# Two cross-attention layers, each with feed-forward, the second a mixture of experts

A Trainium2 kernel in raw Bass, and a series of changes to it. Each change is traced through the code, then its result is given.

The kernel programs each engine's instruction stream by hand: PE does matmuls and transposes into the eight banks of `ps`, ACT copies and exponentiates out of PSUM, DVE does normalization, quantization and residual sums, and Pool takes part of the elementwise work. Layer 0 is a cosine-weighted cross-attention followed by a quantized gated feed-forward; layer 1 is a multi-head cross-attention, run as `unit` per head and token half, followed by a top-two mixture of experts. Large operands are split into a high and a low part so that PE can use `fp32r` products. Ordering between engines comes from named semaphores: a producer adds to a count with `then_inc`, usually 1 and 16 for a DMA, and a consumer waits for the running count. Many dependences between two instructions of one engine are also held by a count, through `link` or a named semaphore.

## The inputs

The reference program's inputs, by name, type and shape:

~~~text
x: float32 [8, 128, 128]
ctx_768: float32 [8, 128, 96]
L0_xattn_Wv: float32 [64, 128]
L0_xattn_bv: float32 [64]
L0_xattn_Wt: float32 [64, 96]
L0_xattn_bt: float32 [64]
L0_ffn_w_gate: float32 [384, 128]
L0_ffn_w_up: float32 [384, 128]
L0_ffn_w_down: float32 [128, 384]
L1_xattn_Wq: float32 [128, 1024]
L1_xattn_Wk: float32 [96, 1024]
L1_xattn_Wv: float32 [96, 1024]
L1_xattn_Wout: float32 [1024, 128]
L1_xattn_bout: float32 [128]
L1_ffn_gate_w: float32 [128, 8]
L1_ffn_gate_b: float32 [8]
L1_ffn_w1: float32 [8, 128, 512]
L1_ffn_b1: float32 [8, 512]
L1_ffn_w2: float32 [8, 512, 128]
L1_ffn_b2: float32 [8, 128]
~~~

## The kernel

This version passes the check below. Parts that the changes do not touch are left out, as marked.

~~~python
import concourse.bass as bass
from concourse import mybir
from contextlib import ExitStack
def xattn_ffn_two_layers(nc, x, ctx_768, L0_xattn_Wv, L0_xattn_bv, L0_xattn_Wt, L0_xattn_bt, L0_ffn_w_gate,
                         L0_ffn_w_up, L0_ffn_w_down, L1_xattn_Wq, L1_xattn_Wk, L1_xattn_Wv, L1_xattn_Wout,
                         L1_xattn_bout, L1_ffn_gate_w, L1_ffn_gate_b, L1_ffn_w1, L1_ffn_b1, L1_ffn_w2,
                         L1_ffn_b2, out):
    fp32, fp32r, u32 = mybir.dt.float32, mybir.dt.float32r, mybir.dt.uint32
    ALU, ACT, AX = mybir.AluOpType, mybir.ActivationFunctionType, mybir.AxisListType
    P = 128
    NB, S, D = x.shape
    C = ctx_768.shape[2]
    T = NB * S
    HALF = T // 2
    CH = NB // 2
    HD = L0_xattn_Wv.shape[0]
    FC0 = L0_ffn_w_gate.shape[0] // P
    BLK = 32
    NBLK = D // BLK
    NH = L1_xattn_Wq.shape[1] // P
    DH = P
    NE, _, F1 = L1_ffn_w1.shape
    FC1 = F1 // P
    assert S == P and D == P and T == 1024 and NH % 2 == 0 and NE % 2 == 0
    LN_EPS = 1e-5
    COS_EPS = 1e-8
    RNORM_MAX = 1e30
    QMAX = 32767.0
    SCALE_MIN = 1e-12
    WMAX = 7.0
    MAGIC = 1.5 * 2.0 ** 23
    MAGIC16 = MAGIC * 2.0 ** -16
    SIG_TOP = 65535.0 / 65536.0
    SM_SCALE = 1.5 * DH ** -0.5
    E1 = 2.718281828459045
    es = ExitStack()
    with es:
        def sb(name, shape, dt=fp32):
            return es.enter_context(nc.sbuf_tensor(name, shape, dt))
        def sem(name):
            return es.enter_context(nc.semaphore(name))
# ... lines 42 to 57 left out
        CW = C + 1
# ... lines 59 to 70 left out
        NWB = 3 * FC0 * NBLK
# ... lines 72 to 80 left out
        BW = D + 1
# ... lines 82 to 87 left out
        Z = sb("Z", [P, C + CH], fp32r)
        rsum = sb("rsum", [P, 2, CH])
        O = sb("O", [C + 1, 2, HALF])
        P_hi = sb("P_hi", [P, NB, HALF], fp32r)
        P_lo = sb("P_lo", [P, NB, HALF], fp32r)
        R = sb("R", [P, 9 * T])
# ... lines 94 to 117 left out
        E = R[:, 0:NB * HALF].rearrange("p (n t) -> p n t", n=NB)
# ... lines 119 to 131 left out
        gates_dram = nc.dram_tensor("gates_dram", [NE, T], fp32).ap()
        ps = es.enter_context(nc.psum_tensor("ps", [P, 8, HALF], fp32))
        def chunks(bank, n=CH):
            return ps[:, bank, 0:n * P].rearrange("p (b d) -> p b d", b=n)
# ... lines 136 to 173 left out
        LAG = 3
        MAX_AT = [1, 1, 2, 1, 2, 1, 0, 0]
        FIRST_MAX_BANKS = (2, 3, 5, 7)
        Z_AT = 6
        O_AT = 3
        Y_AT = 5
        assert sum(MAX_AT) == 2 * CH and len(MAX_AT) == NB and LAG <= O_AT < Y_AT
        HI_DVE = (0, 2, 4, 6)
        LO_DVE = (3, 7)
        HI_ACT = tuple(t for t in range(NB) if t not in HI_DVE)
        LO_POOL = tuple(t for t in range(NB) if t not in LO_DVE)
        NT = 2 * FC1
        HID_HI_DVE = (0, 2, 4, 6)
        HID_LO_POOL = (1, 5)
        HID_LO_DVE = tuple(s for s in range(NT) if s not in HID_LO_POOL)
        assert NT == NB
        def hid_split(e, s):
            if s in HID_LO_POOL:
                return hid_lo_pool, len(HID_LO_POOL) * e + HID_LO_POOL.index(s) + 1
            return hid_lo_dve, len(HID_LO_DVE) * e + HID_LO_DVE.index(s) + 1
        @block.sync
        def _(sp):
            def load(dst, src, s):
                sp.dma_start(dst, src).then_inc(s, 16)
# ... lines 198 to 230 left out
        def _(pool):
# ... lines 232 to 245 left out
            def rstd_pow(k):
                b = slice(0, NB) if k < 2 else slice((k % 2) * CH, (k % 2 + 1) * CH)
                pool.wait_ge(var_ready, k + 1)
                nc.gpsimd.tensor_tensor(out=rstd[:, b], in0=var_eps[:, b], in1=minus_half[:, b],
                                        op=ALU.pow).then_inc(rstd_ready, 1)
            def norm_pow(i):
                pool.wait_ge(nsq_ready, i + 1)
                nc.gpsimd.tensor_tensor(out=rn[:, i, :], in0=nsq[:, i, :], in1=minus_half[:, 0:NB],
                                        op=ALU.pow).then_inc(rn_pow, 1)
# ... lines 255 to 266 left out
            def stage_A(h, buf):
                src_hi = A_hi[:, bass.ds(h, 1), :].rearrange("p o c -> p (o c)").bitcast(fp32)
                src_lo = A_lo[:, bass.ds(h, 1), :].rearrange("p o c -> p (o c)").bitcast(fp32)
                nc.gpsimd.tensor_copy(Acur_hi[:, buf, :], src_hi)
                nc.gpsimd.tensor_copy(Acur_lo[:, buf, :], src_lo).then_inc(Acur_ready, 1)
            pool.wait_ge(A_lo_ready, 1)
            stage_A(0, 0)
            stage_A(1, 1)
            pool.wait_ge(b1T_ready, 1)
            pool.wait_ge(ld["w1"], 16)
            pool.wait_ge(ld["w2"], 16 * NE)
# ... lines 278 to 288 left out
            def exp_lo(u, t):
                n = NB * u + t
                if t in HI_DVE:
                    pool.wait_ge(p_hi_dve, len(HI_DVE) * u + HI_DVE.index(t) + 1)
                else:
                    pool.wait_ge(exp_ready, n + 1)
                nc.gpsimd.tensor_tensor(out=P_lo[:, t, :], in0=E[:, t, :], in1=P_hi[:, t, :].bitcast(fp32),
                                        op=ALU.subtract).then_inc(p_lo_pool, 1)
# ... lines 297 to 311 left out
            def hidden_lo(e, s):
                if s in HID_HI_DVE:
                    pool.wait_ge(hid_hi_dve, len(HID_HI_DVE) * e + HID_HI_DVE.index(s) + 1)
                else:
                    pool.wait_ge(hid_ready, NT * e + s + 1)
                nc.gpsimd.tensor_tensor(out=P_lo[:, s, :], in0=E[:, s, :], in1=P_hi[:, s, :].bitcast(fp32),
                                        op=ALU.subtract).then_inc(hid_lo_pool, 1)
            def w1_low(e, buf):
                pool.wait_ge(w1_hi_ready, e - 1)
                nc.gpsimd.tensor_tensor(out=w1_lo[:, buf, :], in0=w1[:, bass.ds(e, 1), :].rearrange("p o f -> p (o f)"),
                                        in1=w1_hi[:, buf, :].bitcast(fp32), op=ALU.subtract).then_inc(w1_lo_ready, 1)
            def w2_low(e, buf):
                pool.wait_ge(w2_hi_ready, e - 1)
                nc.gpsimd.tensor_tensor(out=w2_lo[:, buf, :],
                                        in0=w2[:, bass.ds(e, 1), :, :].rearrange("p o c d -> p (o c d)"),
                                        in1=w2_hi[:, buf, :].bitcast(fp32), op=ALU.subtract).then_inc(w2_lo_ready, 1)
            def add_term(e, hf, first=False):
                pool.wait_ge(term_ready, 2 * e + hf + 1)
                if first:
                    pool.wait_ge(moe_init, hf + 1)
                else:
                    pool.wait_ge(moe_added, 2 * e + hf - 1)
                c = slice(hf * HALF, (hf + 1) * HALF)
                nc.gpsimd.tensor_tensor(out=moeT[:, c], in0=term[:, c], in1=moeT[:, c], op=ALU.add
                                        ).then_inc(moe_added, 1)
            def expert(e, buf, last=False):
                if not last:
                    w1_low(e + 1, 1 - buf)
                for s in range(NT):
                    if s in HID_LO_POOL:
                        hidden_lo(e, s)
                    if s == 0:
                        add_term(e - 1, 0)
                    if s == FC1:
                        add_term(e - 1, 1)
                        if not last:
                            w2_low(e + 1, 1 - buf)
# ... lines 349 to 367 left out
        def _(pe):
            mm, tr = nc.tensor.matmul, nc.tensor.transpose
            def transpose_half(k, h, bank):
                for j in range(CH):
                    pe.wait_ge(xn_ready, NB * k + CH * h + j + 1)
                    i = tr(ps[:, bank, j * P:(j + 1) * P], xn[:, CH * h + j, :], ident[:, :])
                i.then_inc(xT_ps, 1)
            def keep_clock_up(bank, n):
                for _ in range(n):
                    mm(ps[:, bank, 0:P], ones[:, :], ones[:, :], start=True, stop=True)
# ... lines 378 to 386 left out
            tr(ps[0:C, 2, 0:HD], wt0[:, :], ident[0:HD, 0:HD])
            tr(ps[0:D, 2, HD:2 * HD], wv0[:, :], ident[0:HD, 0:HD]).then_inc(wT0_ps, 1)
            pe.wait_ge(wT0_ready, 1)
            for h in range(2):
# ... lines 391 to 395 left out
            def squared_norms(i, sq, bank):
                for b in range(NB):
                    j = mm(ps[:, bank, b:b + 1], sq[:, b * P:(b + 1) * P], ones[0:HD, 0:1],
                           start=True, stop=True)
                j.then_inc(nsq_ps, 1)
            keep_clock_up(7, 3)
            pe.wait_ge(t_ready, 2)
            for h in range(2):
                pe.wait_ge(xT_ready, h + 1)
                mm(ps[0:HD, 3 + h, :], wT0[:, 1, :], xnT[:, h * HALF:(h + 1) * HALF], start=True, stop=True
                   ).then_inc(v_ps, 1)
# ... lines 407 to 423 left out
            def head_transposes(h):
# ... lines 425 to 429 left out
                tr(ps[:, bank, D:D + C], wk[:, cols], ident[0:C, 0:C])
                tr(ps[:, bank, D + C:D + 2 * C], wv[:, cols], ident[0:C, 0:C]).then_inc(hT_ps, 1)
            def head_products(h):
                pe.wait_ge(hT_ready, h + 1)
# ... lines 434 to 446 left out
            pe.wait_ge(wq_ready, 1)
            pe.wait_ge(AB_ready, NH)
            for j in range(3 * FC0):
                w, c = j // FC0, j % FC0
                i = tr(ps[:, (3, 4, 2)[w], c * P:(c + 1) * P],
                       wf[:, w, c * NBLK:(c + 1) * NBLK, :].rearrange("p n k -> p (n k)"), ident[:, :])
                if c == FC0 - 1:
                    i.then_inc(wfT_ps, 1)
            pe.wait_ge(ld["small"], 80)
            tr(ps[:, 7, 0:NE * FC1], b1n[:, :], ident[0:NE * FC1, 0:NE * FC1]).then_inc(b1T_ps, 1)
            pe.wait_ge(b1T_ready, 1)
            def spread_max(k):
                pe.wait_ge(am_ready, k + 1)
                mm(ps[:, 7, 0:P], amax[:, k, 3:4].to_broadcast([P, P]), ident[:, :], start=True, stop=True
                   ).then_inc(amT_ps, 1)
            keep_clock_up(7, 8)
            spread_max(0)
            keep_clock_up(2, 6)
            pe.wait_ge(x_added, 1)
            for b in range(NB):
                if b % CH == 0:
                    pe.wait_ge(xq_ready, b // CH + 1)
                i = tr(ps[:, 5 + b // CH, (b % CH) * P:(b % CH + 1) * P], xn[:, b, :], ident[:, :])
                if b % CH == CH - 1:
                    i.then_inc(xT_ps, 1)
            for j in range(4 * FC0):
                w, c, h = j // (2 * FC0), j // 2 % FC0, j % 2
                if j < 2:
                    pe.wait_ge(xT_ready, 2 + h + 1)
                    pe.wait_ge(wfT_ready, j + 1)
                if j == 2:
                    pe.wait_ge(wfT_ready, 3)
                if j >= 5:
                    pe.wait_ge(raw_ready, j - 4)
                mm(ps[:, j % 5, :], wfT[:, w * FC0 + c, :], xnT[:, h * HALF:(h + 1) * HALF], start=True, stop=True
                   ).then_inc(raw_ps, 1)
                if j == 8:
                    spread_max(1)
            spread_max(2)
            spread_max(3)
            pe.wait_ge(raw_ready, 4 * FC0)
            keep_clock_up(4, 16)
            spread_max(4)
            keep_clock_up(4, 12)
            for b in range(NB):
                if b % CH == 0:
# ... lines 493 to 500 left out
            def project(head, f, hb):
# ... lines 502 to 506 left out
                mm(o, Acur_hi[:, hb, :], xnT_lo[:, cols], start=False, stop=False)
                mm(o, Acur_lo[:, hb, :], xnT_hi[:, cols], start=False, stop=True).then_inc(q_ps, 1)
            def max_tile(u, f, hb, n, first=False):
                qc, kh = n // 2, n % 2
# ... lines 511 to 519 left out
            def max_row(u):
                pe.wait_ge(z_ready, u + 1)
                for qc in range(CH):
                    i = mm(ps[0:C + 1, 7, qc * P:(qc + 1) * P], Z[:, qc:qc + C + 1], ident_r[:, :], start=True,
                           stop=True)
                i.then_inc(z_ps, 1)
# ... lines 526 to 544 left out
            def y_place(f, j):
                return ps[:, 4 + f, j * BW:(j + 1) * BW] if j < CH - 1 else ps[:, 6, 0:BW]
            def project_out(u, head, f):
                pe.wait_ge(o_ready, u + 1)
                for j in range(CH):
                    i = mm(y_place(f, j), O[:, f, j * P:(j + 1) * P], Bh[:, bass.ds(head, 1), :].rearrange("p o d -> p (o d)"),
                           start=True, stop=True)
                i.then_inc(y_ps, 1)
            def unit(u, head, f, hb, first=False, second=False, n_next=2):
                n_max = 0
                for t in range(NB):
                    score_tile(u, f, hb, t, first)
                    if t == 0 and n_next == 2:
                        pe.wait_ge(q_lo_ready, u + 2)
                        if not (first or second):
                            pe.wait_ge(y_added, u - 1)
                        project(head + 1, f, 1 - hb)
                    if t == LAG and first:
                        pe.wait_ge(bout_added, 1)
                    if t == LAG and not (first or second):
                        pe.wait_ge(y_added, u - 1)
                    for k in range(2):
                        if n_next >= 1 and k < MAX_AT[t]:
                            max_tile(u + 1, 1 - f, hb if f == 0 else 1 - hb, n_max)
                            n_max += 1
                        if k == 0 and t >= LAG:
                            output_chunk(u, f, t - LAG)
                        elif k == 0 and not first:
                            output_chunk(u - 1, 1 - f, t - LAG + NB)
                    if n_next >= 1 and t == Z_AT:
                        max_row(u + 1)
                    if t == Y_AT and not first:
                        if n_next == 2:
                            pe.wait_ge(q_lo_ready, u + 3)
                        project_out(u - 1, head if f == 1 else head - 1, 1 - f)
            transpose_half(2, 0, 0)
            pe.wait_ge(ctx_split, 2)
            pe.wait_ge(xT_lo_ready, 1)
            pe.wait_ge(x_added, 3)
            project(0, 0, 0)
            transpose_half(2, 1, 1)
# ... lines 586 to 603 left out
            def router():
                pe.wait_ge(xT_ready, 6)
                pe.wait_ge(xT_lo_ready, 3)
                for b in range(NB):
                    i = mm(ps[:, 7, b * NE:(b + 1) * NE], xnT[:, b * P:(b + 1) * P], gw[:, :], start=True, stop=True)
                i.then_inc(logit_ps, 1)
            def transpose_gates():
                pe.wait_ge(gates_ready, 1)
                for b in range(NB):
                    i = tr(ps[0:NE, 6 + b // CH, (b % CH) * P:(b % CH + 1) * P], gates[:, b, :], ident[:, :])
                i.then_inc(gT_ps, 1)
            def gate_bias():
                pe.wait_ge(gT_ready, 1)
                for h in range(2):
                    mm(ps[:, 6 + h, :], b2[:, :], gatesT[:, h * HALF:(h + 1) * HALF], start=True, stop=True
                       ).then_inc(b2_ps, 1)
# ... lines 620 to 633 left out
            def output_tile(e, buf, s, first=False, second=False):
# ... lines 635 to 638 left out
                if c == 0 and not (first or second):
                    pe.wait_ge(term_ready, 2 * (e - 2) + hf + 1)
                if c == 0 and second:
                    pe.wait_ge(moe_init, hf + 1)
                o, w = ps[:, 4 + 2 * buf + hf, :], slice(c * D, (c + 1) * D)
                mm(o, w2_hi[:, buf, w], P_hi[:, s, :], start=(c == 0), stop=False)
                mm(o, w2_lo[:, buf, w], P_hi[:, s, :], start=False, stop=False)
                mm(o, w2_hi[:, buf, w], P_lo[:, s, :], start=False, stop=(c == FC1 - 1)).then_inc(ey_ps, 1)
            def outputs(e, buf):
                for s in range(FC1):
                    hidden_tile(e, buf, s + FC1)
                    output_tile(e, buf, s)
                for s in range(FC1):
                    hidden_tile(e + 1, 1 - buf, s)
                    output_tile(e, buf, s + FC1)
# ... lines 654 to 698 left out
        def _(act):
            af, count = nc.scalar.activation, [0]
            def link(ins):
                count[0] += 1
                ins.then_inc(act_done, 1)
                act.wait_ge(act_done, count[0])
# ... lines 705 to 708 left out
            act.dma_start(wv, L1_xattn_Wv).then_inc(ld["watt"], 16)
            def cols(h):
                return slice(h * HALF, (h + 1) * HALF)
            act.wait_ge(const_ready, 1)
            af(ident_r[:, :], ident[:, :], ACT.Copy).then_inc(ident_r_ready, 1)
            for h in range(2):
                act.wait_ge(ctxT_ps, h + 1)
                af(ctxT[:, cols(h)], ps[0:C, h, :], ACT.Copy)
                af(ctxT_hi[0:C, cols(h)], ps[0:C, h, :], ACT.Copy).then_inc(ctxT_ready, 1)
            act.wait_ge(wT0_ps, 1)
            af(wT0[0:C, 0, :], ps[0:C, 2, 0:HD], ACT.Copy)
            af(wT0[:, 1, :], ps[:, 2, HD:2 * HD], ACT.Copy).then_inc(wT0_ready, 1)
            def with_bias(src_ps, bias, dst, dst_sq, ready):
                for h in range(2):
                    act.wait_ge(src_ps, h + 1)
                    af(dst[:, cols(h)], ps[0:HD, 3 + h, :], ACT.Identity, bias=bias[:, 0:1])
                    af(dst_sq[:, cols(h)], ps[0:HD, 3 + h, :], ACT.Square, bias=bias[:, 0:1]).then_inc(ready, 1)
            def evacuate_xT(k, bank, plain=True):
                for h in range(2):
                    act.wait_ge(xT_ps, 2 * k + h + 1)
                    af(xnT[:, cols(h)], ps[:, bank + h, :], ACT.Copy).then_inc(xT_ready, 1)
            with_bias(t_ps, bt0, tT, tsq, t_ready)
            evacuate_xT(0, 5)
            with_bias(v_ps, bv0, vT, vsq, v_ready)
            def keep_products(h):
                act.wait_ge(AB_ps, h + 1)
                bank = (2, 7)[h % 2]
                af(A32[:, h, :], ps[:, bank, 0:C], ACT.Copy)
                af(A_hi[:, h, :], ps[:, bank, 0:C], ACT.Copy)
                af(Bh[0:C, h, 0:D], ps[0:C, bank, P:P + D], ACT.Copy).then_inc(AB_ready, 1)
            for h in range(NH):
                act.wait_ge(hT_ps, h + 1)
                if h >= 2:
                    act.wait_ge(AB_ps, h - 1)
                af(hT[:, h % 2, :], ps[:, 3 + h % 2, 0:D + 2 * C], ACT.Copy).then_inc(hT_ready, 1)
                if h >= 1:
                    keep_products(h - 1)
            keep_products(NH - 1)
            for w in range(3):
                act.wait_ge(wfT_ps, w + 1)
                af(wfT[:, w * FC0:(w + 1) * FC0, :], chunks((3, 4, 2)[w], FC0), ACT.Copy).then_inc(wfT_ready, 1)
            act.wait_ge(b1T_ps, 1)
            af(b1T[:, :], ps[:, 7, 0:NE * FC1], ACT.Copy).then_inc(b1T_ready, 1)
            evacuate_xT(1, 5)
            for j in range(4 * FC0):
                act.wait_ge(raw_ps, j + 1)
                dst = (g_raw, u_raw)[j // (2 * FC0)]
                af(dst[:, j // 2 % FC0, cols(j % 2)], ps[:, j % 5, :], ACT.Copy).then_inc(raw_ready, 1)
            def first_quant_step(k, t):
                af(t, t, ACT.Identity, bias=magic[:, 0:1], scale=qs[:, k, 1:2]).then_inc(vq_ready, 1)
            act.wait_ge(A_lo_ready, 1)
            for c in range(FC0):
                act.wait_ge(ng_ready, c + 1)
                af(sig[:, c, :], g_raw[:, c, :], ACT.Sigmoid, scale=qs[:, 1, 0:1]).then_inc(sig_ready, 1)
            act.wait_ge(inv_ready, 1)
            for c in range(FC0):
                first_quant_step(2, u_raw[:, c, :])
            act.wait_ge(inv_ready, 2)
            for c in range(1, FC0):
                first_quant_step(3, sig[:, c, :])
            act.wait_ge(inv_ready, 3)
            first_quant_step(4, sig[:, :, cols(1)])
            def split_xT(k, h, bank):
                act.wait_ge(xT_ps, 2 * k + h + 1)
                af(xnT_hi[:, cols(h)], ps[:, bank, :], ACT.Copy).then_inc(xT_hi_ready, 1)
                if k == 3:
                    if h == 0:
                        act.wait_ge(xT_lo_ready, 3)
                    af(xnT[:, cols(h)], ps[:, bank, :], ACT.Copy).then_inc(xT_ready, 1)
            nc.scalar.preload_act_table(ACT.Exp)
            split_xT(2, 0, 0)
            def queries_hi(u, f, hb):
                act.wait_ge(q_ps, u + 1)
                af(qT_hi[0:C, hb, cols(f)], ps[0:C, 6, :], ACT.Copy).then_inc(q_hi_ready, 1)
            def max_row(u, f, hb):
                act.wait_ge(z_ps, u + 1)
                af(qT_hi[C:C + 1, hb, cols(f)], ps[C:C + 1, 7, :], ACT.Copy).then_inc(mrow_ready, 1)
            def take_output(u, f):
                act.wait_ge(pv_ps, NB * (u + 1))
                af(O[:, f, :], ps[0:CW, 4 + f, :], ACT.Copy).then_inc(o_ready, 1)
            def unit(u, f, hb, first=False, n_next=2):
                for t in range(NB):
                    act.wait_ge(st_ps, NB * u + t + 1)
                    if not first:
                        act.wait_ge(pv_ps, NB * (u - 1) + t + 1)
                    i = af(E[:, t, :], ps[:, t % 2, :], ACT.Exp, scale=SM_SCALE)
                    if t in HI_ACT:
                        i = af(P_hi[:, t, :], ps[:, t % 2, :], ACT.Exp, scale=SM_SCALE)
                    i.then_inc(exp_ready, 1)
                    if t == 1 and n_next == 2:
                        queries_hi(u + 2, f, 1 - hb)
                    if t == O_AT and not first:
                        take_output(u - 1, 1 - f)
                    if t == Z_AT and n_next >= 1:
                        max_row(u + 1, 1 - f, hb if f == 0 else 1 - hb)
# ... lines 804 to 839 left out
            for h in range(2):
                act.wait_ge(b2_ps, h + 1)
                af(moeT[:, cols(h)], ps[:, 6 + h, :], ACT.Copy).then_inc(moe_init, 1)
            for s in range(FC1 + 2, NT):
                hidden(1, 1, s)
# ... lines 845 to 849 left out
        def _(dve):
            v, count = nc.vector, [0]
            def link(ins):
                count[0] += 1
                ins.then_inc(dve_done, 1)
                dve.wait_ge(dve_done, count[0])
            def cols(h):
                return slice(h * HALF, (h + 1) * HALF)
            def chunk_stats(h):
                for b in range(h * CH, (h + 1) * CH):
                    i = v.bn_stats(bstat[:, b, :], xs[:, b, :])
                return i
            def layer_norm_stats(h=None):
                b0, b1 = (0, NB) if h is None else (h * CH, (h + 1) * CH)
                for b in range(b0, b1):
                    i = v.bn_aggr(mv[:, b, :], bstat[:, b, :])
                link(i)
                v.tensor_scalar(var_eps[:, b0:b1], mv[:, b0:b1, 1], LN_EPS, None, ALU.add).then_inc(var_ready, 1)
            def half(t, h):
                return t[:, h * CH:(h + 1) * CH, :]
            def layer_norm(k, h=None):
                dve.wait_ge(rstd_ready, k + 1 if h is None else 2 * k + h - 1)
                for b in range(NB) if h is None else range(h * CH, (h + 1) * CH):
                    i = v.tensor_scalar(xn[:, b, :], xs[:, b, :], mv[:, b, 0:1], rstd[:, b:b + 1], ALU.subtract,
                                        ALU.mult)
                    i.then_inc(xn_ready, 1)
# ... lines 876 to 894 left out
            def per_block(t):
                return t[:, :].rearrange("p (n o) -> p n o", o=1).to_broadcast([P, NWB, BLK])
            link(v.tensor_tensor(w3, w3, per_block(wf_rs), ALU.mult))
            link(v.tensor_scalar(w3, w3, WMAX, -WMAX - 1.0, ALU.min, ALU.max))
            link(v.tensor_scalar(w3, w3, MAGIC, MAGIC, ALU.add, ALU.subtract))
            v.tensor_tensor(w3, w3, per_block(wf_s), ALU.mult).then_inc(wq_ready, 1)
            def norms(i, bank):
                dve.wait_ge(nsq_ps, i + 1)
                v.tensor_copy(nsq[:, i, :], ps[:, bank, 0:NB]).then_inc(nsq_ready, 1)
            def clamp_norms(i):
                dve.wait_ge(rn_pow, i + 1)
                v.tensor_scalar(rn[:, i, :], rn[:, i, :], RNORM_MAX, None, ALU.min).then_inc(rn_ready, 1)
            norms(0, 2)
            norms(1, 7)
# ... lines 909 to 918 left out
            for h in range(2):
                dve.wait_ge(dots_ps, h + 1)
                i = v.tensor_tensor(half(cosr, h), chunks(5 + h), half(cosr, h), ALU.mult)
            i.then_inc(x_added, 1)
            dve.wait_ge(x_added, 1)
            for h in range(2):
                link(v.tensor_tensor(half(xs, h), half(xs, h), half(cosr, h), ALU.add))
                i = chunk_stats(h)
            link(i)
            def global_max(k):
                dve.wait_ge(amT_ps, k + 1)
                link(v.tensor_reduce(qs[:, k, 7:8], ps[:, 7, 0:P], AX.X, ALU.max))
            def quant_scale(k, unit):
                s_q = 1.0 / QMAX if unit is None else qs[:, k, 2:3]
                link(v.tensor_scalar(qs[:, k, 0:1], qs[:, k, 7:8], s_q, SCALE_MIN, ALU.mult, ALU.max))
                if unit is None:
                    return v.reciprocal(qs[:, k, 1:2], qs[:, k, 0:1])
                link(v.reciprocal(qs[:, k, 3:4], qs[:, k, 0:1]))
                return v.tensor_scalar(qs[:, k, 1:2], qs[:, k, 3:4], unit, None, ALU.mult)
            def unit_over_qmax(k, unit):
                return v.tensor_scalar(qs[:, k, 2:3], unit, 1.0 / QMAX, None, ALU.mult)
            def first_quant_step(k, t):
                return v.tensor_scalar(t, t, qs[:, k, 1:2], MAGIC, ALU.mult, ALU.add)
            def second_quant_step(t):
                return v.tensor_scalar(t, t, MAGIC, None, ALU.subtract)
            def part_max(k, c, src):
                return v.tensor_reduce(amax[:, k, c:c + 1], src, AX.X, ALU.max, apply_absolute_value=True)
            def join_max(k):
                v.tensor_reduce(amax[:, k, 3:4], amax[:, k, 0:3], AX.X, ALU.max).then_inc(am_ready, 1)
            layer_norm_stats()
            layer_norm(1)
            dve.wait_ge(xn_ready, 2 * NB)
            v.tensor_reduce(amax[:, 0, 3:4], xn[:, :, :], AX.XY, ALU.max, apply_absolute_value=True
                            ).then_inc(am_ready, 1)
            global_max(0)
            link(quant_scale(0, None))
            for h in range(2):
                link(first_quant_step(0, half(xn, h)))
                second_quant_step(half(xn, h)).then_inc(xq_ready, 1)
            sx = qs[:, 0, 0:1]
            unit_over_qmax(1, sx)
            unit_over_qmax(2, sx)
            for c in range(FC0):
                dve.wait_ge(raw_ready, 2 * (c + 1))
                i = part_max(1, c, g_raw[:, c, :])
            link(i)
            join_max(1)
            global_max(1)
            link(quant_scale(1, sx))
            for c in range(FC0):
                link(first_quant_step(1, g_raw[:, c, :]))
                second_quant_step(g_raw[:, c, :]).then_inc(ng_ready, 1)
            sg = qs[:, 1, 0:1]
            unit_over_qmax(3, sg)
            for c in range(FC0):
                dve.wait_ge(raw_ready, 2 * (FC0 + c + 1))
                i = part_max(2, c, u_raw[:, c, :])
            link(i)
            join_max(2)
            def times_sigmoid(c):
                dve.wait_ge(sig_ready, c + 1)
                link(v.tensor_scalar(sig[:, c, :], sig[:, c, :], SIG_TOP, MAGIC16, ALU.min, ALU.add))
                link(v.scalar_tensor_tensor(out=sig[:, c, :], in0=sig[:, c, :], scalar=MAGIC16, in1=g_raw[:, c, :],
                                            op0=ALU.subtract, op1=ALU.mult))
                return part_max(3, c, sig[:, c, :])
            times_sigmoid(0)
            global_max(2)
            quant_scale(2, sx).then_inc(inv_ready, 1)
            su = qs[:, 2, 0:1]
            for c in range(1, FC0):
                i = times_sigmoid(c)
            link(i)
            join_max(3)
            for c in range(FC0):
                dve.wait_ge(vq_ready, c + 1)
                i = second_quant_step(u_raw[:, c, :])
            global_max(3)
            quant_scale(3, sg).then_inc(inv_ready, 1)
            dve.wait_ge(inv_ready, 2)
            link(first_quant_step(3, sig[:, 0, :]))
            for c in range(FC0):
                if c >= 1:
                    dve.wait_ge(vq_ready, FC0 + c)
                link(v.scalar_tensor_tensor(out=sig[:, c, :], in0=sig[:, c, :], scalar=MAGIC, in1=u_raw[:, c, :],
                                            op0=ALU.subtract, op1=ALU.mult))
                i = part_max(4, c, sig[:, c, :])
            link(i)
            join_max(4)
            so_unit = qs[:, 5, 0:1]
            link(v.tensor_scalar(so_unit, qs[:, 3, 0:1], su, None, ALU.mult))
            unit_over_qmax(4, so_unit)
            global_max(4)
            quant_scale(4, so_unit).then_inc(inv_ready, 1)
            dve.wait_ge(inv_ready, 3)
            link(first_quant_step(4, sig[:, :, cols(0)]))
            second_quant_step(sig[:, :, cols(0)]).then_inc(no_ready, 1)
            dve.wait_ge(vq_ready, 2 * FC0)
            second_quant_step(sig[:, :, cols(1)]).then_inc(no_ready, 1)
            def add_down(h):
                dve.wait_ge(down_ps, h + 1)
                return v.scalar_tensor_tensor(out=half(xs, h), in0=chunks(5 + h), scalar=qs[:, 4, 0:1],
                                              in1=half(xs, h), op0=ALU.mult, op1=ALU.add)
            def split_xT(k, h, bank):
                dve.wait_ge(xT_hi_ready, 2 * (k - 2) + h + 1)
                if k == 3 and h == 1:
                    dve.wait_ge(xT_ready, 6)
                v.tensor_tensor(xnT_lo[:, cols(h)], ps[:, bank, :], xnT_hi[:, cols(h)].bitcast(fp32),
                                ALU.subtract).then_inc(xT_lo_ready, 1)
            link(add_down(0))
            link(chunk_stats(0))
            layer_norm_stats(0)
            add_down(1).then_inc(x_added, 2)
            layer_norm(2, 0)
            dve.wait_ge(x_added, 3)
            link(chunk_stats(1))
            layer_norm_stats(1)
            split_xT(2, 0, 0)
            layer_norm(2, 1)
            def queries_lo(u, f, hb):
                dve.wait_ge(q_hi_ready, u + 1)
                v.tensor_tensor(qT_lo[:, hb, cols(f)], ps[0:C, 6, :], qT_hi[0:C, hb, cols(f)].bitcast(fp32),
                                ALU.subtract).then_inc(q_lo_ready, 1)
            def tile_max(u, n, first=False):
                dve.wait_ge(max_ps, 2 * CH * u + n + 1)
                v.tensor_reduce(tmax[:, n:n + 1], ps[:, FIRST_MAX_BANKS[n % 4] if first else 2 + n % 2, :], AX.X, ALU.max).then_inc(max_read, 1)
            def join_tiles(u, first=False):
                dve.wait_ge(max_read, 2 * CH * (u + 1))
                if not first:
                    dve.wait_ge(z_ps, u)
                v.tensor_reduce(Z[:, C:C + CH], tmax[:, :].rearrange("p (q a) -> p q a", a=2), AX.X, ALU.max,
                                negate=True).then_inc(z_ready, 1)
# ... lines 1050 to 1058 left out
            def add_head(u, f):
                dve.wait_ge(y_ps, u + 1)
                y = ps[:, 4 + f, 0:(CH - 1) * BW].rearrange("p (j d) -> p j d", d=BW)
                y_last = ps[:, 6, 0:BW]
                v.reciprocal(rsum[:, f, 0:CH - 1], y[:, :, D])
                v.reciprocal(rsum[:, f, CH - 1:CH], y_last[:, D:BW]).then_inc(rs_ready, 1)
                dve.wait_ge(rs_ready, u + 1)
                for j in range(CH):
                    b = f * CH + j
                    i = v.scalar_tensor_tensor(out=xs[:, b, :], in0=y[:, j, 0:D] if j < CH - 1 else y_last[:, 0:D],
                                               scalar=rsum[:, f, j:j + 1], in1=xs[:, b, :], op0=ALU.mult, op1=ALU.add)
                i.then_inc(y_added, 1)
            def unit(u, f, hb, first=False, n_next=2):
                n_max = 0
                for t in range(NB):
                    for k in range(2):
                        if n_next >= 1 and k < MAX_AT[t]:
                            tile_max(u + 1, n_max)
                            n_max += 1
                            if n_max == 2 * CH:
                                join_tiles(u + 1)
                        if k == 0:
                            split_exp(u, t)
                    if t == 1 and n_next == 2:
                        queries_lo(u + 2, f, 1 - hb)
                    if t == Y_AT + 1 and not first:
                        add_head(u - 1, 1 - f)
            queries_lo(0, 0, 0)
            split_xT(2, 1, 1)
            for n in range(2 * CH):
                tile_max(0, n, first=True)
            join_tiles(0, first=True)
            queries_lo(1, 1, 0)
            dve.wait_ge(bout_ps, 1)
            v.tensor_tensor(xs[:, :, :], xs[:, :, :],
                            ps[:, 4, 0:D].rearrange("p (o d) -> p o d", o=1).to_broadcast([P, NB, D]), ALU.add
                            ).then_inc(bout_added, 1)
            unit(0, 0, 0, first=True)
            dve.wait_ge(bout_added, 1)
            unit(1, 1, 0)
            with dve.Fori(0, NH // 2 - 1) as i:
                for k in range(4):
                    unit(4 * i + 2 + k, k % 2, (k // 2 + 1) % 2)
            unit(2 * NH - 2, 0, 1, n_next=1)
            unit(2 * NH - 1, 1, 1, n_next=0)
            dve.wait_ge(y_added, 2 * NH - 1)
            link(chunk_stats(0))
            layer_norm_stats(0)
            layer_norm(3, 0)
            split_xT(3, 0, 7)
            add_head(2 * NH - 1, 1)
            dve.wait_ge(y_added, 2 * NH)
            link(chunk_stats(1))
            layer_norm_stats(1)
            layer_norm(3, 1)
            def split_hidden(e, s):
                dve.wait_ge(hid_ready, NT * e + s + 1)
                if s in HID_HI_DVE:
                    v.tensor_copy(P_hi[:, s, :], E[:, s, :]).then_inc(hid_hi_dve, 1)
                    dve.wait_ge(hid_hi_dve, len(HID_HI_DVE) * e + HID_HI_DVE.index(s) + 1)
                if s in HID_LO_DVE:
                    v.tensor_tensor(P_lo[:, s, :], E[:, s, :], P_hi[:, s, :].bitcast(fp32), ALU.subtract
                                    ).then_inc(hid_lo_dve, 1)
            for s in range(2):
                split_hidden(0, s)
            split_xT(3, 1, 6)
            for s in range(2, FC1):
                split_hidden(0, s)
            dve.wait_ge(logit_ps, 1)
            link(v.tensor_tensor(logit[:, :, :], ps[:, 7, 0:NB * NE].rearrange("p (b e) -> p b e", e=NE),
                                 gb[:, :].rearrange("p (o e) -> p o e", o=1).to_broadcast([P, NB, NE]), ALU.add))
            for b in range(NB):
                i = v.max(top[:, b, :], logit[:, b, :])
            link(i)
            for b in range(NB):
                i = v.max_index(topi[:, b, :], top[:, b, :], logit[:, b, :])
            v.tensor_tensor(dtop[:, :], top[:, :, 1], top[:, :, 0], ALU.subtract).then_inc(dtop_ready, 1)
            link(v.tensor_copy(iota_f[:, :], iota_i[:, :]))
            link(v.tensor_copy(topf[:, :, :], topi[:, :, :]))
            for s in range(FC1, FC1 + 2):
                split_hidden(0, s)
            dve.wait_ge(etop_ready, 1)
            link(v.tensor_scalar(g01[:, 1, :], etop[:, :], 1.0, None, ALU.add))
            link(v.reciprocal(g01[:, 0, :], g01[:, 1, :]))
            link(v.tensor_tensor(g01[:, 1, :], etop[:, :], g01[:, 0, :], ALU.mult))
            def along_e(a):
                return a.rearrange("p (b o) -> p b o", o=1).to_broadcast([P, NB, NE])
            iota_b = iota_f[:, :].rearrange("p (o e) -> p o e", o=1).to_broadcast([P, NB, NE])
            for j, g in ((0, gate_a), (1, gate_b)):
                link(v.tensor_tensor(g[:, :, :], iota_b, topf[:, :, j:j + 1].to_broadcast([P, NB, NE]), ALU.is_equal))
                link(v.tensor_tensor(g[:, :, :], g[:, :, :], along_e(g01[:, j, :]), ALU.mult))
            v.tensor_tensor(gates[:, :, :], gate_a[:, :, :], gate_b[:, :, :], ALU.add).then_inc(gates_ready, 1)
            for s in range(FC1 + 2, NT):
                split_hidden(0, s)
            def weigh(e, buf, hf, k, first=False):
                dve.wait_ge(ey_ps, NT * e + FC1 * (hf + 1))
                if hf == 0:
                    dve.wait_ge(gate_row[buf], 16 * k)
                if not first:
                    dve.wait_ge(moe_added, 2 * (e - 1) + hf + 1)
                v.tensor_tensor(term[:, cols(hf)], ps[:, 4 + 2 * buf + hf, :], gate_rows[:, buf, cols(hf)], ALU.mult
                                ).then_inc(term_ready, 1)
            def w1_high(e, buf):
                dve.wait_ge(hid_ready, NT * (e - 1))
                v.tensor_copy(b1cur[:, buf, :], b1T[:, bass.ds(FC1 * e, FC1)])
                v.tensor_copy(w1_hi[:, buf, :], w1[:, bass.ds(e, 1), :].rearrange("p o f -> p (o f)")
                              ).then_inc(w1_hi_ready, 1)
            def w2_high(e, buf):
                dve.wait_ge(ey_ps, NT * (e - 1))
                v.tensor_copy(w2_hi[:, buf, :], w2[:, bass.ds(e, 1), :, :].rearrange("p o c d -> p (o c d)")
                              ).then_inc(w2_hi_ready, 1)
            def expert(e, buf, k, last=False):
                if not last:
                    w1_high(e + 1, 1 - buf)
                for s in range(NT):
                    split_hidden(e, s)
                    if s == 0:
                        weigh(e - 1, 1 - buf, 0, k + buf)
                    if s == FC1:
                        weigh(e - 1, 1 - buf, 1, None)
                        if not last:
                            w2_high(e + 1, 1 - buf)
            w1_high(2, 0)
            for s in range(FC1 + 1):
                split_hidden(1, s)
            for s in range(FC1 + 1, NT):
                split_hidden(1, s)
            weigh(0, 0, 0, 1, first=True)
            weigh(0, 0, 1, None, first=True)
            w2_high(2, 0)
            with dve.Fori(0, NE // 2 - 2) as i:
                expert(2 * i + 2, 0, i + 1)
                expert(2 * i + 3, 1, i + 1)
            expert(NE - 2, 0, NE // 2 - 1)
            expert(NE - 1, 1, NE // 2 - 1, last=True)
            weigh(NE - 1, 1, 0, NE // 2)
            weigh(NE - 1, 1, 1, None)
            for h in range(2):
                dve.wait_ge(moe_ps, h + 1)
                v.tensor_tensor(half(xs, h), chunks(h), half(xs, h), ALU.add).then_inc(out_ready, 1)
_INS = ['x', 'ctx_768', 'L0_xattn_Wv', 'L0_xattn_bv', 'L0_xattn_Wt', 'L0_xattn_bt', 'L0_ffn_w_gate', 'L0_ffn_w_up',
        'L0_ffn_w_down', 'L1_xattn_Wq', 'L1_xattn_Wk', 'L1_xattn_Wv', 'L1_xattn_Wout', 'L1_xattn_bout',
        'L1_ffn_gate_w', 'L1_ffn_gate_b', 'L1_ffn_w1', 'L1_ffn_b1', 'L1_ffn_w2', 'L1_ffn_b2']
_OUTS = [((8, 128, 128), 'float32')]
def kernel(**inputs):
    import numpy as _np
# ... lines 1205 to 1209 left out
    for name in _INS:
        a = _np.ascontiguousarray(inputs[name])
        arrays[f"in_{name}_dram"] = a
        args.append(nc.dram_tensor(f"in_{name}_dram", a.shape, _mybir.dt.from_np(a.dtype), kind="ExternalInput").ap())
    for i, (shape, dtype) in enumerate(_OUTS):
        dt = _mybir.dt.from_np(_np.dtype(dtype))
        args.append(nc.dram_tensor(f"out_{i}_dram", shape, dt, kind="ExternalOutput").ap())
# ... lines 1217 to 1221 left out
~~~

## The check

Each version is built for the chip and then run in the instruction-level simulator with its race detector on. The run must end, and the outputs must be finite and agree with the reference within bounds. A version can fail by a data race (a PSUM bank conflict among them), a semaphore race, a deadlock, NaN or inf, wrong values, a read of memory that it has not written, or a refusal by the build. The simulator fills memory that was never written with NaN and refuses most reads of bytes that still belong to an earlier tile.

## Change 1, to the kernel above

~~~diff
--- before.py
+++ after.py
@@ -453,16 +453,15 @@
                 if c == FC0 - 1:
                     i.then_inc(wfT_ps, 1)
             pe.wait_ge(ld["small"], 80)
-            tr(ps[:, 7, 0:NE * FC1], b1n[:, :], ident[0:NE * FC1, 0:NE * FC1]).then_inc(b1T_ps, 1)
-            pe.wait_ge(b1T_ready, 1)
+            pe.wait_ge(x_added, 1)
+            tr(ps[:, 0, 0:NE * FC1], b1n[:, :], ident[0:NE * FC1, 0:NE * FC1]).then_inc(b1T_ps, 1)
             def spread_max(k):
                 pe.wait_ge(am_ready, k + 1)
                 mm(ps[:, 7, 0:P], amax[:, k, 3:4].to_broadcast([P, P]), ident[:, :], start=True, stop=True
                    ).then_inc(amT_ps, 1)
-            keep_clock_up(7, 8)
             spread_max(0)
+            pe.wait_ge(wfT_ready, 3)
             keep_clock_up(2, 6)
-            pe.wait_ge(x_added, 1)
             for b in range(NB):
                 if b % CH == 0:
                     pe.wait_ge(xq_ready, b // CH + 1)
@@ -471,11 +470,10 @@
                     i.then_inc(xT_ps, 1)
             for j in range(4 * FC0):
                 w, c, h = j // (2 * FC0), j // 2 % FC0, j % 2
+                if j == 0:
+                    pe.wait_ge(b1T_ready, 1)
                 if j < 2:
                     pe.wait_ge(xT_ready, 2 + h + 1)
-                    pe.wait_ge(wfT_ready, j + 1)
-                if j == 2:
-                    pe.wait_ge(wfT_ready, 3)
                 if j >= 5:
                     pe.wait_ge(raw_ready, j - 4)
                 mm(ps[:, j % 5, :], wfT[:, w * FC0 + c, :], xnT[:, h * HALF:(h + 1) * HALF], start=True, stop=True
@@ -748,25 +746,30 @@
                 act.wait_ge(wfT_ps, w + 1)
                 af(wfT[:, w * FC0:(w + 1) * FC0, :], chunks((3, 4, 2)[w], FC0), ACT.Copy).then_inc(wfT_ready, 1)
             act.wait_ge(b1T_ps, 1)
-            af(b1T[:, :], ps[:, 7, 0:NE * FC1], ACT.Copy).then_inc(b1T_ready, 1)
+            af(b1T[:, :], ps[:, 0, 0:NE * FC1], ACT.Copy).then_inc(b1T_ready, 1)
             evacuate_xT(1, 5)
+            nc.scalar.preload_act_table(ACT.Sigmoid)
+            def first_quant_step(k, t):
+                af(t, t, ACT.Identity, bias=magic[:, 0:1], scale=qs[:, k, 1:2]).then_inc(vq_ready, 1)
             for j in range(4 * FC0):
                 act.wait_ge(raw_ps, j + 1)
                 dst = (g_raw, u_raw)[j // (2 * FC0)]
                 af(dst[:, j // 2 % FC0, cols(j % 2)], ps[:, j % 5, :], ACT.Copy).then_inc(raw_ready, 1)
-            def first_quant_step(k, t):
-                af(t, t, ACT.Identity, bias=magic[:, 0:1], scale=qs[:, k, 1:2]).then_inc(vq_ready, 1)
+                if j == 9:
+                    act.wait_ge(inv_ready, 1)
+                    for c in range(1, FC0):
+                        first_quant_step(1, g_raw[:, c, :])
             act.wait_ge(A_lo_ready, 1)
             for c in range(FC0):
                 act.wait_ge(ng_ready, c + 1)
                 af(sig[:, c, :], g_raw[:, c, :], ACT.Sigmoid, scale=qs[:, 1, 0:1]).then_inc(sig_ready, 1)
-            act.wait_ge(inv_ready, 1)
+            act.wait_ge(inv_ready, 2)
             for c in range(FC0):
                 first_quant_step(2, u_raw[:, c, :])
-            act.wait_ge(inv_ready, 2)
+            act.wait_ge(inv_ready, 3)
             for c in range(1, FC0):
                 first_quant_step(3, sig[:, c, :])
-            act.wait_ge(inv_ready, 3)
+            act.wait_ge(inv_ready, 4)
             first_quant_step(4, sig[:, :, cols(1)])
             def split_xT(k, h, bank):
                 act.wait_ge(xT_ps, 2 * k + h + 1)
@@ -964,9 +967,12 @@
             link(i)
             join_max(1)
             global_max(1)
-            link(quant_scale(1, sx))
-            for c in range(FC0):
-                link(first_quant_step(1, g_raw[:, c, :]))
+            quant_scale(1, sx).then_inc(inv_ready, 1)
+            dve.wait_ge(inv_ready, 1)
+            link(first_quant_step(1, g_raw[:, 0, :]))
+            second_quant_step(g_raw[:, 0, :]).then_inc(ng_ready, 1)
+            for c in range(1, FC0):
+                dve.wait_ge(vq_ready, c)
                 second_quant_step(g_raw[:, c, :]).then_inc(ng_ready, 1)
             sg = qs[:, 1, 0:1]
             unit_over_qmax(3, sg)
@@ -990,15 +996,15 @@
             link(i)
             join_max(3)
             for c in range(FC0):
-                dve.wait_ge(vq_ready, c + 1)
+                dve.wait_ge(vq_ready, FC0 - 1 + c + 1)
                 i = second_quant_step(u_raw[:, c, :])
             global_max(3)
             quant_scale(3, sg).then_inc(inv_ready, 1)
-            dve.wait_ge(inv_ready, 2)
+            dve.wait_ge(inv_ready, 3)
             link(first_quant_step(3, sig[:, 0, :]))
             for c in range(FC0):
                 if c >= 1:
-                    dve.wait_ge(vq_ready, FC0 + c)
+                    dve.wait_ge(vq_ready, 2 * FC0 - 1 + c)
                 link(v.scalar_tensor_tensor(out=sig[:, c, :], in0=sig[:, c, :], scalar=MAGIC, in1=u_raw[:, c, :],
                                             op0=ALU.subtract, op1=ALU.mult))
                 i = part_max(4, c, sig[:, c, :])
@@ -1020,8 +1026,8 @@
                                               in1=half(xs, h), op0=ALU.mult, op1=ALU.add)
             def split_xT(k, h, bank):
                 dve.wait_ge(xT_hi_ready, 2 * (k - 2) + h + 1)
-                if k == 3 and h == 1:
-                    dve.wait_ge(xT_ready, 6)
+                if k == 3:
+                    dve.wait_ge(xT_ready, 4 + h + 1)
                 v.tensor_tensor(xnT_lo[:, cols(h)], ps[:, bank, :], xnT_hi[:, cols(h)].bitcast(fp32),
                                 ALU.subtract).then_inc(xT_lo_ready, 1)
             link(add_down(0))
@@ -1083,6 +1089,10 @@
                         queries_lo(u + 2, f, 1 - hb)
                     if t == Y_AT + 1 and not first:
                         add_head(u - 1, 1 - f)
+                        if n_next == 0:
+                            dve.wait_ge(y_added, u)
+                            link(chunk_stats(0))
+                            layer_norm_stats(0)
             queries_lo(0, 0, 0)
             split_xT(2, 1, 1)
             for n in range(2 * CH):
@@ -1101,11 +1111,7 @@
                     unit(4 * i + 2 + k, k % 2, (k // 2 + 1) % 2)
             unit(2 * NH - 2, 0, 1, n_next=1)
             unit(2 * NH - 1, 1, 1, n_next=0)
-            dve.wait_ge(y_added, 2 * NH - 1)
-            link(chunk_stats(0))
-            layer_norm_stats(0)
             layer_norm(3, 0)
-            split_xT(3, 0, 7)
             add_head(2 * NH - 1, 1)
             dve.wait_ge(y_added, 2 * NH)
             link(chunk_stats(1))
~~~

The change moves the `b1T` transpose to `ps` bank 0, gives ACT part of the `g_raw` quantization, renumbers several `inv_ready` and `vq_ready` waits, moves chunk statistics into `unit`, and removes the DVE call `split_xT(3, 0, 7)`. Two things are to be checked: whether `xT_lo_ready` reaches every count its waiters require, and whether the DVE's `inv_ready` wait before `first_quant_step(4, ...)` covers `quant_scale(4, so_unit)`.

DVE's `split_xT` raises `xT_lo_ready` once per call, and three calls remain: `split_xT(2, 0, 0)`, `split_xT(2, 1, 1)` and `split_xT(3, 1, 6)`. The last waits for `xT_ready` at `4 + h + 1` = 6, which needs both of ACT's `k == 3` copies into `xnT`. The `h == 0` copy stands behind `act.wait_ge(xT_lo_ready, 3)`. The third increment waits for ACT, and ACT waits for the third increment, so layer 1 would deadlock.

DVE meets another fault earlier, in layer 0. `inv_ready` now has four increments, from `quant_scale` 1, 2, 3 and 4. `quant_scale(4, so_unit)` writes `qs[:, 4, 1:2]` and makes count 4. The next line, `dve.wait_ge(inv_ready, 3)`, was already met before `first_quant_step(3, sig[:, 0, :])`, so nothing holds `first_quant_step(4, sig[:, :, cols(0)])` back from reading that column. The Trainium skill's "VectorE: DVE Perf Modes" reports a per-partition scalar that one op wrote read stale by the next op when no semaphore stands between them. This is a data race on `qs`. `dve.wait_ge(vq_ready, 2 * FC0)`, just after, is also short.

Verdict: it fails with a data race.

Result: the version failed with a data race.

~~~text
RaceCondition: Single-core race (core 0)
READ(qs) without proper synchronization with prior op WRITE(qs) which is DVE instruction #141, but this READ is only synchronized with DVE instructions through #140.
Prior Instruction I-3309 : DVE TensorScalarPtr wait:S[dve_done]>=46 out=[dt.float32@qs_set+33:[[64, 128], [1, 1]]] in=[dt.float32@qs_set+35:[[64, 128], [1, 1]], dt.float32@qs_set+40:[[64, 128], [1, 1]]] op0=AluOpType.mult reverse0=False op1=AluOpType.bypass reverse1=False apply_transpose=False is_tensor_scalar_addr=False is_scalar_tensor_tensor=False is_tensor_tensor_scan=False negate_second_output=False  update:S[inv_ready]++1
[cut]
~~~

## Change 2, to the kernel above

~~~diff
--- before.py
+++ after.py
@@ -453,16 +453,15 @@
                 if c == FC0 - 1:
                     i.then_inc(wfT_ps, 1)
             pe.wait_ge(ld["small"], 80)
-            tr(ps[:, 7, 0:NE * FC1], b1n[:, :], ident[0:NE * FC1, 0:NE * FC1]).then_inc(b1T_ps, 1)
-            pe.wait_ge(b1T_ready, 1)
+            pe.wait_ge(x_added, 1)
+            tr(ps[:, 0, 0:NE * FC1], b1n[:, :], ident[0:NE * FC1, 0:NE * FC1]).then_inc(b1T_ps, 1)
             def spread_max(k):
                 pe.wait_ge(am_ready, k + 1)
                 mm(ps[:, 7, 0:P], amax[:, k, 3:4].to_broadcast([P, P]), ident[:, :], start=True, stop=True
                    ).then_inc(amT_ps, 1)
-            keep_clock_up(7, 8)
             spread_max(0)
+            pe.wait_ge(wfT_ready, 3)
             keep_clock_up(2, 6)
-            pe.wait_ge(x_added, 1)
             for b in range(NB):
                 if b % CH == 0:
                     pe.wait_ge(xq_ready, b // CH + 1)
@@ -471,11 +470,10 @@
                     i.then_inc(xT_ps, 1)
             for j in range(4 * FC0):
                 w, c, h = j // (2 * FC0), j // 2 % FC0, j % 2
+                if j == 0:
+                    pe.wait_ge(b1T_ready, 1)
                 if j < 2:
                     pe.wait_ge(xT_ready, 2 + h + 1)
-                    pe.wait_ge(wfT_ready, j + 1)
-                if j == 2:
-                    pe.wait_ge(wfT_ready, 3)
                 if j >= 5:
                     pe.wait_ge(raw_ready, j - 4)
                 mm(ps[:, j % 5, :], wfT[:, w * FC0 + c, :], xnT[:, h * HALF:(h + 1) * HALF], start=True, stop=True
@@ -748,25 +746,30 @@
                 act.wait_ge(wfT_ps, w + 1)
                 af(wfT[:, w * FC0:(w + 1) * FC0, :], chunks((3, 4, 2)[w], FC0), ACT.Copy).then_inc(wfT_ready, 1)
             act.wait_ge(b1T_ps, 1)
-            af(b1T[:, :], ps[:, 7, 0:NE * FC1], ACT.Copy).then_inc(b1T_ready, 1)
+            af(b1T[:, :], ps[:, 0, 0:NE * FC1], ACT.Copy).then_inc(b1T_ready, 1)
             evacuate_xT(1, 5)
+            nc.scalar.preload_act_table(ACT.Sigmoid)
+            def first_quant_step(k, t):
+                af(t, t, ACT.Identity, bias=magic[:, 0:1], scale=qs[:, k, 1:2]).then_inc(vq_ready, 1)
             for j in range(4 * FC0):
                 act.wait_ge(raw_ps, j + 1)
                 dst = (g_raw, u_raw)[j // (2 * FC0)]
                 af(dst[:, j // 2 % FC0, cols(j % 2)], ps[:, j % 5, :], ACT.Copy).then_inc(raw_ready, 1)
-            def first_quant_step(k, t):
-                af(t, t, ACT.Identity, bias=magic[:, 0:1], scale=qs[:, k, 1:2]).then_inc(vq_ready, 1)
+                if j == 9:
+                    act.wait_ge(inv_ready, 1)
+                    for c in range(1, FC0):
+                        first_quant_step(1, g_raw[:, c, :])
             act.wait_ge(A_lo_ready, 1)
             for c in range(FC0):
                 act.wait_ge(ng_ready, c + 1)
                 af(sig[:, c, :], g_raw[:, c, :], ACT.Sigmoid, scale=qs[:, 1, 0:1]).then_inc(sig_ready, 1)
-            act.wait_ge(inv_ready, 1)
+            act.wait_ge(inv_ready, 2)
             for c in range(FC0):
                 first_quant_step(2, u_raw[:, c, :])
-            act.wait_ge(inv_ready, 2)
+            act.wait_ge(inv_ready, 3)
             for c in range(1, FC0):
                 first_quant_step(3, sig[:, c, :])
-            act.wait_ge(inv_ready, 3)
+            act.wait_ge(inv_ready, 4)
             first_quant_step(4, sig[:, :, cols(1)])
             def split_xT(k, h, bank):
                 act.wait_ge(xT_ps, 2 * k + h + 1)
@@ -964,9 +967,12 @@
             link(i)
             join_max(1)
             global_max(1)
-            link(quant_scale(1, sx))
-            for c in range(FC0):
-                link(first_quant_step(1, g_raw[:, c, :]))
+            quant_scale(1, sx).then_inc(inv_ready, 1)
+            dve.wait_ge(inv_ready, 1)
+            link(first_quant_step(1, g_raw[:, 0, :]))
+            second_quant_step(g_raw[:, 0, :]).then_inc(ng_ready, 1)
+            for c in range(1, FC0):
+                dve.wait_ge(vq_ready, c)
                 second_quant_step(g_raw[:, c, :]).then_inc(ng_ready, 1)
             sg = qs[:, 1, 0:1]
             unit_over_qmax(3, sg)
@@ -990,15 +996,15 @@
             link(i)
             join_max(3)
             for c in range(FC0):
-                dve.wait_ge(vq_ready, c + 1)
+                dve.wait_ge(vq_ready, FC0 - 1 + c + 1)
                 i = second_quant_step(u_raw[:, c, :])
             global_max(3)
             quant_scale(3, sg).then_inc(inv_ready, 1)
-            dve.wait_ge(inv_ready, 2)
+            dve.wait_ge(inv_ready, 3)
             link(first_quant_step(3, sig[:, 0, :]))
             for c in range(FC0):
                 if c >= 1:
-                    dve.wait_ge(vq_ready, FC0 + c)
+                    dve.wait_ge(vq_ready, 2 * FC0 - 1 + c)
                 link(v.scalar_tensor_tensor(out=sig[:, c, :], in0=sig[:, c, :], scalar=MAGIC, in1=u_raw[:, c, :],
                                             op0=ALU.subtract, op1=ALU.mult))
                 i = part_max(4, c, sig[:, c, :])
@@ -1009,10 +1015,10 @@
             unit_over_qmax(4, so_unit)
             global_max(4)
             quant_scale(4, so_unit).then_inc(inv_ready, 1)
-            dve.wait_ge(inv_ready, 3)
+            dve.wait_ge(inv_ready, 4)
             link(first_quant_step(4, sig[:, :, cols(0)]))
             second_quant_step(sig[:, :, cols(0)]).then_inc(no_ready, 1)
-            dve.wait_ge(vq_ready, 2 * FC0)
+            dve.wait_ge(vq_ready, 3 * FC0 - 1)
             second_quant_step(sig[:, :, cols(1)]).then_inc(no_ready, 1)
             def add_down(h):
                 dve.wait_ge(down_ps, h + 1)
~~~

The change moves the `b1T` transpose to `ps` bank 0, reorders PE waits around it, gives ACT part of the `g_raw` quantization, and renumbers `inv_ready` and `vq_ready` waits. Two things are to be checked: whether every `inv_ready` and `vq_ready` threshold names the increment its reader needs, and whether ACT has finished reading `ps` banks 0 and 2 before PE next writes them.

DVE raises `inv_ready` in `quant_scale` 1, 2, 3 and 4, in that order. ACT waits for 1, 2, 3 and 4 before its steps on `g_raw`, `u_raw`, `sig` and `cols(1)`; DVE waits for 1, 3 and 4 before its own steps. FC0 is 3, since `L0_ffn_w_gate` has 384 rows and `P` is 128. ACT raises `vq_ready` twice for `g_raw`, three times for `u_raw`, twice for `sig` and once for `cols(1)`: running totals 2, 5, 7, 8. DVE waits for 1 and 2, then 3 to 5, then 6 and 7, then 8, each before reading that same slice.

ACT's wait at `j == 9` can be met, because PE issues `spread_max(1)` after `j == 8` and the highest `raw_ready` count that DVE needs to feed it is 6.

The `b1T` copy reads bank 0 and raises `b1T_ready`; PE waits for it at `j == 0`, ahead of its next write there. The third `wfT` copy reads bank 2, and `pe.wait_ge(wfT_ready, 3)` stands before `keep_clock_up(2, 6)`. Both reads are over before PE writes.

Verdict: it passes the check.

Result: the version passed the check.

## Change 3, on top of change 2

~~~diff
--- before.py
+++ after.py
@@ -1004,7 +1004,7 @@
             link(first_quant_step(3, sig[:, 0, :]))
             for c in range(FC0):
                 if c >= 1:
-                    dve.wait_ge(vq_ready, 2 * FC0 - 1 + c)
+                    dve.wait_ge(vq_ready, FC0 + c)
                 link(v.scalar_tensor_tensor(out=sig[:, c, :], in0=sig[:, c, :], scalar=MAGIC, in1=u_raw[:, c, :],
                                             op0=ALU.subtract, op1=ALU.mult))
                 i = part_max(4, c, sig[:, c, :])
@@ -1015,10 +1015,10 @@
             unit_over_qmax(4, so_unit)
             global_max(4)
             quant_scale(4, so_unit).then_inc(inv_ready, 1)
-            dve.wait_ge(inv_ready, 4)
+            dve.wait_ge(inv_ready, 3)
             link(first_quant_step(4, sig[:, :, cols(0)]))
             second_quant_step(sig[:, :, cols(0)]).then_inc(no_ready, 1)
-            dve.wait_ge(vq_ready, 3 * FC0 - 1)
+            dve.wait_ge(vq_ready, 2 * FC0)
             second_quant_step(sig[:, :, cols(1)]).then_inc(no_ready, 1)
             def add_down(h):
                 dve.wait_ge(down_ps, h + 1)
~~~

The change sets three DVE waits to lower thresholds: `vq_ready` in the loop multiplying `sig` by `u_raw`, and `inv_ready` and `vq_ready` around the final quantization of `sig`. Two things are to be checked: whether the `vq_ready` thresholds imply that ACT has finished the `sig` slices read next, and whether `inv_ready` at 3 implies that `quant_scale(4, so_unit)` has written `qs[:, 4, 1:2]`.

FC0 is 3, since `L0_ffn_w_gate` has 384 rows and `P` is 128. ACT raises `vq_ready` twice for `g_raw` (1, 2), three times for `u_raw` (3 to 5), for `sig[:, 1, :]` and `sig[:, 2, :]` (6, 7) and for `cols(1)` (8). The loop waits for `FC0 + c`, which is 4 at `c` = 1 and 5 at `c` = 2. Both counts belong to `u_raw`, and DVE already waited for 5 before its last `second_quant_step(u_raw[:, c, :])`.

ACT starts on `sig[:, 1, :]` after `inv_ready` 3, the same count that releases DVE. So at `c` = 1 the `scalar_tensor_tensor` can read the slice while ACT is rewriting it in place, and subtract `MAGIC` from elements to which it has not yet been added. That is a data race.

Two later faults follow on DVE's queue. `quant_scale(4, so_unit)` makes `inv_ready` 4, so a wait for 3 does not cover its write of `qs[:, 4, 1:2]`. `vq_ready` at 6 does not cover `cols(1)`, which is count 8. The loop is reached first.

Verdict: it fails with a data race.

Result: the version failed with a data race.

~~~text
RaceCondition: Single-core race (core 0)
READ(R) without proper synchronization with prior op WRITE(R) which is Activation instruction #81, but this READ is only synchronized with Activation instructions through #80.
Prior Instruction I-2504 : ACT Activation wait:S[inv_ready]>=3 out=[dt.float32@R_set+7168:[[9216, 128], [1, 1024]]] in=[dt.float32@R_set+7168:[[9216, 128], [1, 1024]], dt.float32@magic_set:[[1, 128], [1, 1]], dt.float32@qs_set+25:[[64, 128], [1, 1]], 0] func=ActivationFunctionType.Identity  update:S[vq_ready]++1
[cut]
~~~

## Change 4, on top of change 2

~~~diff
--- before.py
+++ after.py
@@ -1116,6 +1116,7 @@
             dve.wait_ge(y_added, 2 * NH)
             link(chunk_stats(1))
             layer_norm_stats(1)
+            split_xT(3, 0, 7)
             layer_norm(3, 1)
             def split_hidden(e, s):
                 dve.wait_ge(hid_ready, NT * e + s + 1)
@@ -1131,8 +1132,7 @@
             for s in range(2, FC1):
                 split_hidden(0, s)
             dve.wait_ge(logit_ps, 1)
-            link(v.tensor_tensor(logit[:, :, :], ps[:, 7, 0:NB * NE].rearrange("p (b e) -> p b e", e=NE),
-                                 gb[:, :].rearrange("p (o e) -> p o e", o=1).to_broadcast([P, NB, NE]), ALU.add))
+            link(v.tensor_copy(logit[:, :, :].rearrange("p b e -> p (b e)"), ps[:, 7, 0:NB * NE]))
             for b in range(NB):
                 i = v.max(top[:, b, :], logit[:, b, :])
             link(i)
@@ -1162,7 +1162,7 @@
                     dve.wait_ge(gate_row[buf], 16 * k)
                 if not first:
                     dve.wait_ge(moe_added, 2 * (e - 1) + hf + 1)
-                v.tensor_tensor(term[:, cols(hf)], ps[:, 4 + 2 * buf + hf, :], gate_rows[:, buf, cols(hf)], ALU.mult
+                v.tensor_tensor(term[:, cols(hf)], ps[:, 4 + hf, :], gate_rows[:, buf, cols(hf)], ALU.mult
                                 ).then_inc(term_ready, 1)
             def w1_high(e, buf):
                 dve.wait_ge(hid_ready, NT * (e - 1))
@@ -1187,10 +1187,10 @@
             w1_high(2, 0)
             for s in range(FC1 + 1):
                 split_hidden(1, s)
+            weigh(0, 0, 0, 1, first=True)
             for s in range(FC1 + 1, NT):
                 split_hidden(1, s)
-            weigh(0, 0, 0, 1, first=True)
-            weigh(0, 0, 1, None, first=True)
+            weigh(0, 0, 1, 1, first=True)
             w2_high(2, 0)
             with dve.Fori(0, NE // 2 - 2) as i:
                 expert(2 * i + 2, 0, i + 1)
@@ -1198,7 +1198,7 @@
             expert(NE - 2, 0, NE // 2 - 1)
             expert(NE - 1, 1, NE // 2 - 1, last=True)
             weigh(NE - 1, 1, 0, NE // 2)
-            weigh(NE - 1, 1, 1, None)
+            weigh(NE - 1, 1, 1, NE // 2)
             for h in range(2):
                 dve.wait_ge(moe_ps, h + 1)
                 v.tensor_tensor(half(xs, h), chunks(h), half(xs, h), ALU.add).then_inc(out_ready, 1)
~~~

The change adds a DVE call `split_xT(3, 0, 7)` before `layer_norm(3, 1)`, copies `logit` from PSUM without adding `gb`, makes `weigh` read bank `4 + hf`, and moves the first `weigh` earlier. Two things are to be checked: whether each `xT_lo_ready` count still stands for the `xnT_lo` half its waiters read, and whether `weigh` reads the bank `output_tile` wrote for that expert.

The version it starts from already calls `split_xT(3, 0, 7)` after `layer_norm(3, 0)`, making `xT_lo_ready` 3. The added call repeats half 0 as count 4, and half 1 moves to 5. Count 3 still means half 0, and it releases ACT at `act.wait_ge(xT_lo_ready, 3)` to read the same transposed half again into `xnT`, raising `xT_ready` to 5.

The added call reads `ps` bank 7 as well. It waits only for `xT_hi_ready` at 3, already met by the first call; the `xT_ready` wait applies only for `k == 3 and h == 1`. Neither it nor the DVE lines between the two calls wait for count 5, so DVE and ACT can read bank 7 together. The Trainium skill's "PSUM — Partial Sum Buffer" counts two such reads as a collision that corrupts data.

`output_tile` writes bank `4 + 2 * buf + hf`, but `weigh` reads `4 + hf`: with `buf` = 1 it takes banks 4 and 5 instead of 6 and 7. `logit` also loses `gb`. DVE reaches both only after the bank 7 race.

Verdict: it fails with a data race.

Result: the version failed with a data race.

~~~text
PsumBankConflict: PSUM bank conflict (core 0): DVE READ(ps) and the earlier Activation READ(ps) both use PSUM bank 7, partitions 0-31, and nothing orders them: the earlier instruction is Activation instruction #327 and engine DVE is only synchronized with Activation instructions through #326. Two engines may not access one 2048-byte PSUM bank within the same 32-partition quadrant at the same time, reads included and whether or not their bytes overlap (here partitions 0-127 on Activation and 0-127 on DVE): the bank is one single-ported RAM per partition and the hardware does not arbitrate. On trn2 the NEFF runs to completion and NRT reports TRAINIUM_NC_ERROR_TYPE_PSUM_COLLISION (NRT_EXEC_COMPLETED_WITH_ERR, code 1004), a colliding read can return corrupted data and a colliding Activation or DVE write is mostly dropped; measured for every pairing of a PE write, an Activation read or write and a DVE read or write in one block, clean across quadrants and across banks. Order the two with a semaphore wait, or put them on different banks. (neuron-cc's scheduler fences such pairs, in a pass concourse does not run; Tile serializes the accesses to each PSUM bank.)
[cut]
~~~
